# A change to a kernel

A Trainium2 kernel in Tile. Each change is traced through the code before it is run; then its result is given, and at the end why.

## The inputs

From the reference program:

~~~python
kernel_name = 'mk_gnn_resnorm_d2_gnn_r8_8beab9'
~~~

The reference program's inputs, by name, type and shape:

~~~text
x: float32 [6250, 128]
src: int32 [100000]
dst: int32 [100000]
edge_attr_16: float32 [100000, 16]
L0_gnn_W1: float32 [272, 128]
L0_gnn_b1: float32 [128]
L0_gnn_W2: float32 [128, 128]
L0_gnn_b2: float32 [128]
L0_gnn_W3: float32 [256, 128]
L0_gnn_b3: float32 [128]
L0_gnn_W4: float32 [128, 128]
L0_gnn_b4: float32 [128]
L1_gnn_eps: float32 []
L1_gnn_W1: float32 [128, 128]
L1_gnn_b1: float32 [128]
L1_gnn_W2: float32 [128, 128]
L1_gnn_b2: float32 [128]
L1_gnn_gamma: float32 [128]
L1_gnn_beta: float32 [128]
~~~

## The kernel

This version passes the check below. Parts that the changes do not touch are left out, as marked.

~~~python
from contextlib import ExitStack
import concourse.bass as bass
import concourse.tile as tile
from concourse import mybir
from concourse._compat import with_exitstack
F32 = mybir.dt.float32
F16 = mybir.dt.float16
BF16 = mybir.dt.bfloat16
I32 = mybir.dt.int32
AF = mybir.ActivationFunctionType
OP = mybir.AluOpType
AX = mybir.AxisListType
PSUM = bass.MemoryType.PSUM
DRAM = bass.MemoryType.DRAM
N = 6250
E = 100000
D = 128
DE = 16
NB = 49
NS = 196
EP = NS * 512
LO = 32
WS = 96
WT = 72
NQ = 32 * (NS - 1) + WS
RING = 1536
NC = 13
TB = 125
TC = 500
EPS = 1e-5
KW = 5
NW = 1250
NWB = 10
SL = 880
SN = 1776
FAR = 8192
TAIL = 80 * 1279 + SN - SL - E
NJ = 25
CJ = 250
HS = 1024.0
QS = 16.0
TOP = 65000.0
EC = 7168
NEC = EP // EC
def dram_ap(ap, offset, pattern):
    return bass.AP(tensor=ap.tensor, offset=ap.offset + offset, ap=pattern)
@with_exitstack
def gnn_kernel(ctx, tc, xT, x, srcT, dstT, dstF, sd, efT, ef, src, dst,
# ... lines 49 to 51 left out
    cst = ctx.enter_context(tc.tile_pool(name="cst", bufs=1))
    dr = ctx.enter_context(tc.tile_pool(name="dr", bufs=1, space=DRAM))
    zT = cst.tile([128, N], F32, name="zT")
    flag = cst.tile([1, 1], I32, name="flag")
    w23 = cst.tile([128, D], F32, name="w23")
    b23 = cst.tile([3, D], F32, name="b23")
    b1s = cst.tile([3, 4, D], BF16, name="b1s")
    b4s = cst.tile([3, 4, D], BF16, name="b4s")
    c2s = cst.tile([3, 4, D], BF16, name="c2s")
    bs = cst.tile([3, 1, D], BF16, name="bs")
    ones3 = cst.tile([3, 128], BF16, name="ones3")
    PD = dr.tile([N, D], F32, name="PD")
    X1D = dr.tile([N, D], F32, name="X1D")
    def bcast(ap, n, name, pool=cst, parts=128):
        t = pool.tile([parts, n], F32, name=name)
        nc.scalar.dma_start(t, dram_ap(ap, 0, [[0, parts], [1, n]]))
        return t
    def col(ap, name):
        t = cst.tile([128, 1], F32, name=name)
        nc.scalar.dma_start(t, dram_ap(ap, 0, [[1, 128], [1, 1]]))
        return t
    def weight(ap, name, pool=cst):
        t = pool.tile([128, D], F32, name=name)
        nc.scalar.dma_start(t, ap)
        return t
    pi = cst.tile([128, 1], I32, name="pi")
    nc.gpsimd.iota(pi, pattern=[[0, 1]], base=0, channel_multiplier=1)
    ji = cst.tile([128, 128], I32, name="ji")
    nc.gpsimd.iota(ji, pattern=[[1, 128]], base=0, channel_multiplier=0)
    jf = cst.tile([128, 128], F32, name="jf")
    pf = cst.tile([128, 1], F32, name="pf")
    ident = cst.tile([128, 128], F32, name="ident")
    onesf = cst.tile([128, 1], F32, name="onesf")
    epsc = cst.tile([128, 1], F32, name="epsc")
    w1ab = cst.tile([128, 2, D], F32, name="w1ab")
    w3s = cst.tile([128, 2, D], F32, name="w3s")
    epc = cst.tile([128, 1], F32, name="epc")
    ope = cst.tile([128, 1], F32, name="ope")
    shared = {}
    w4s = cst.tile([128, D], F32, name="w4s")
    v1s = cst.tile([128, D], F32, name="v1s")
    v2s = cst.tile([128, D], F32, name="v2s")
    gab = cst.tile([128, D], F32, name="gab")
    beb = cst.tile([128, D], F32, name="beb")
    def split3(tmp, sel, vs, os):
        n = len(vs)
        parts = [tmp.tile([3, D], BF16, name=f"part{n}{i}") for i in range(n)]
        accs = [tmp.tile([3, D], F32, name=f"acc{n}{i}") for i in range(n)]
# ... lines 100 to 112 left out
    def moments(pool, r, nb, m):
        st = pool.tile([128, 4, 6], F32, name="st_")
        mv = pool.tile([128, 4, 2], F32, name="mv")
        for j in range(nb):
            nc.vector.bn_stats(st[:m, j, :], r[:m, j, :])
        for j in range(nb):
            nc.vector.bn_aggr(mv[:m, j, :], st[:m, j, :])
        return mv
    def shift(mv, rs, nb, m):
        nc.vector.scalar_tensor_tensor(mv[:m, :nb, 0], mv[:m, :nb, 0], -1.0, rs[:m, :nb],
                                       op0=OP.mult, op1=OP.mult)
    def normal(dst_t, r, mv, rs, nb, m):
        for j in range(nb):
            nc.scalar.activation(dst_t[:m, j, :], r[:m, j, :], AF.Identity, bias=mv[:m, j, 0:1],
                                 scale=rs[:m, j:j + 1])
    def mlp0(c, wk, ps, sums, degree, h1=None):
        n0 = 512 * c
        n = min(512, N - n0)
        nb, m = (n + 127) // 128, min(128, n)
        xt = wk.tile([128, 512], F32, name="xt_")
        nc.sync.dma_start(xt[:, :n], xT[:, n0:n0 + n])
        xr = wk.tile([128, 4, D], F32, name="xr")
# ... lines 135 to 140 left out
        pu = ps.tile([128, 512], F32, name="mp")
        nc.tensor.matmul(pu[:, :n], w3s[:, 0, :], xt[:, :n], start=True, stop=False)
        nc.tensor.matmul(pu[:, :n], w23, sums(n0, n), start=False, stop=False)
        nc.tensor.matmul(pu[:, :n], bl, dg, start=False, stop=True)
        yield
        yield
        u = wk.tile([128, 512], F32, name="u")
        nc.scalar.activation(u[:, :n], pu[:, :n], AF.Silu, bias=shared["cols"][0])
        yield
        po = ps.tile([128, 4, D], F32, name="mp")
        nc.tensor.matmul(po[:m, :nb, :].rearrange("p a b -> p (a b)"), ones3[:, :m],
                         b4s[:, :nb, :].rearrange("p a b -> p (a b)"), start=True, stop=False)
        for j in range(nb):
            nc.tensor.matmul(po[:m, j, :], u[:, 128 * j:128 * j + m], w4s, start=False, stop=(j == nb - 1))
        yield
        yield
# ... lines 157 to 162 left out
        v = wk.tile([128, 4], F32, name="v_")
        y = wk.tile([128, 4], F32, name="y_")
        q = wk.tile([128, 4], F32, name="q_")
# ... lines 166 to 184 left out
        x1 = wk.tile([128, 4, D], F32, name="u")
        normal(x1, r, mv, y, nb, m)
        nc.scalar.dma_start(X1D[n0:n0 + n, :].rearrange("(a p) f -> p a f", p=m), x1[:m, :nb, :])
        yield
        if h1 is not None:
            b = 4 * c
            nc.scalar.activation(h1[:m, 0, b:b + nb, :], x1[:m, :nb, :], AF.Copy, scale=HS)
        yield
        pt = ps.tile([128, 512], F32, name="mp")
        for j in range(nb):
            nc.tensor.transpose(pt[:, 128 * j:128 * j + m], x1[:m, j, :], ident[:m, :m])
        yield
        if h1 is not None:
            nc.vector.scalar_tensor_tensor(h1[:m, 1, b:b + nb, :], x1[:m, :nb, :], HS,
                                           h1[:m, 0, b:b + nb, :], op0=OP.mult, op1=OP.subtract)
        yield
        zc = zT[:, n0:n0 + n]
        nc.vector.scalar_tensor_tensor(zc, pt[:, :n], ope, zc, op0=OP.mult, op1=OP.add)
    def mlp1(c, wk, ps):
        n0 = TC * c
        n = min(TC, N - n0)
        nb = n // TB
        def view(ap):
            return ap[n0:n0 + n, :].rearrange("(a p) f -> p a f", p=TB)
        xs = wk.tile([TB, 4, D], F32, name="xs")
        nc.sync.dma_start(xs[:, :nb, :], view(X1D))
        yield
        pu = ps.tile([128, 512], F32, name="mu")
        nc.tensor.matmul(pu[:, :n], v1s, zT[:, n0:n0 + n], start=True, stop=True)
        u = wk.tile([128, 512], F32, name="w")
        nc.scalar.activation(u[:, :n], pu[:, :n], AF.Relu, bias=shared["cols"][1])
        yield
        po = ps.tile([TB, 4, D], F32, name="mo")
        nc.tensor.matmul(po[:, :nb, :].rearrange("p a b -> p (a b)"), ones3[:, :TB],
                         c2s[:, :nb, :].rearrange("p a b -> p (a b)"), start=True, stop=False)
        for j in range(nb):
            nc.tensor.matmul(po[:, j, :], u[:, TB * j:TB * (j + 1)], v2s, start=False, stop=(j == nb - 1))
        r = wk.tile([TB, 4, D], F32, name="r")
        nc.vector.tensor_add(r[:, :nb, :], po[:, :nb, :], xs[:, :nb, :])
        mv = moments(wk, r, nb, TB)
        rs = wk.tile([128, 4], F32, name="rs")
# ... lines 226 to 228 left out
        g = wk.tile([TB, 4, D], F32, name="g")
# ... lines 230 to 234 left out
        nc.gpsimd.tensor_tensor(gv, gv, beb[:TB, None, :].to_broadcast([TB, nb, D]), op=OP.add)
        nc.vector.scalar_tensor_tensor(gv, gv, 0.0, xs[:, :nb, :], op0=OP.max, op1=OP.add)
        mv = moments(wk, g, nb, TB)
        rs = wk.tile([128, 4], F32, name="rs")
# ... lines 239 to 241 left out
        y = wk.tile([TB, 4, D], F32, name="y")
# ... lines 243 to 245 left out
    def windows():
        AD = dr.tile([NJ, 128, NB * CJ], F16, name="AD")
        QD = dr.tile([NQ, 2, D], F16, name="QD")
        ED = dr.tile([NEC, 2 * DE, EC], F16, name="ED")
        WD = dr.tile([2 * DE, 2, D], F16, name="WD")
        RD = dr.tile([EP], F16, name="RD")
        lab = cst.tile([128, NWB * 128], F16, name="lab")
        low = cst.tile([128, NWB * 128], F16, name="low")
        nod = cst.tile([128, NWB * 128], F16, name="nod")
        relw = cst.tile([128, NS * 4], F32, name="relw")
        srcs = cst.tile([128, EP // 128], I32, name="srcs")
        ok = cst.tile([128, 32], F32, name="ok")
        with tc.tile_pool(name="tmp", bufs=1) as tmp, tc.tile_pool(name="pro", bufs=3) as pro, \
                tc.tile_pool(name="prop", bufs=3, space=PSUM) as prop:
            nc.sync.dma_start(w1ab, dram_ap(W1, 0, [[D, 128], [128 * D, 2], [1, D]]))
            dshift = []
            for k in (0, 1, 128):
                t = tmp.tile([98, 1024], I32, name=f"dst{k}")
                nc.scalar.dma_start(t, dram_ap(dstF, SL + k, [[1024, 98], [1, 1024]]))
                dshift.append(t)
            dstr, dstn, dstm = dshift
            xts = []
            for k in range(NC):
                n0, n1 = 512 * k, min(512 * (k + 1), N)
                xt = pro.tile([128, 512], F32, name="xt", bufs=NC)
                nc.sync.dma_start(xt[:, :n1 - n0], xT[:, n0:n1])
                xts.append(xt)
            rows3 = [bcast(v, D, f"row{k}", tmp, 3) for k, v in enumerate((b1, b4, c2))]
            wc = tmp.tile([2 * DE, D], F32, name="wc")
            for k in range(2):
                nc.scalar.dma_start(wc[DE * k:DE * (k + 1)], W1[256:272, :])
            nc.scalar.dma_start(srcs, srcT)
            dsts = tmp.tile([128, EP // 128], I32, name="dsts")
            nc.scalar.dma_start(dsts, dstT)
            sbase = tmp.tile([98, 2, 512], I32, name="sbase")
            nc.gpsimd.iota(sbase, pattern=[[32, 2], [0, 512]], base=-LO, channel_multiplier=64)
            tbase = tmp.tile([98, 8, 128], I32, name="tbase")
            nc.gpsimd.iota(tbase, pattern=[[8, 8], [0, 128]], base=-LO, channel_multiplier=64)
            wbase = tmp.tile([128, NS * 4], I32, name="wbase")
# ... lines 285 to 291 left out
            zq = tmp.tile([128, 2, D], F16, name="zq")
            nc.vector.memset(zq, 0.0)
            nc.vector.tensor_scalar(ident, jf, pf, None, op0=OP.is_equal)
            relh = tmp.tile([98, 1024], F16, name="relh")
            nc.vector.tensor_tensor(relh, dstr, sbase.rearrange("p a b -> p (a b)"), op=OP.subtract)
            nc.sync.dma_start(dram_ap(RD, 0, [[1024, 98], [1, 1024]]), relh)
            sel = cst.tile([3, 3], F32, name="sel")
# ... lines 299 to 302 left out
            ws = tmp.tile([2 * DE, 2, D], F16, name="ws")
# ... lines 304 to 306 left out
            for k in range(NC):
                n0, n = 512 * k, min(512, N - 512 * k)
                nb, m = (n + 127) // 128, min(128, n)
                pp = prop.tile([128, 4, D], F32, name="pp")
                for j in range(nb):
                    nc.tensor.matmul(pp[:m, j, :], xts[k][:, 128 * j:128 * j + m], w1ab[:, 0, :],
                                     start=True, stop=True)
                pt = pro.tile([128, 4, D], F32, name="pt")
                if k % 2:
                    nc.vector.tensor_copy(pt[:m, :nb, :], pp[:m, :nb, :])
                else:
                    nc.scalar.activation(pt[:m, :nb, :], pp[:m, :nb, :], AF.Copy)
                nc.sync.dma_start(PD[n0:n0 + n, :].rearrange("(a p) f -> p a f", p=m), pt[:m, :nb, :])
# ... lines 320 to 323 left out
            relt = tmp.tile([98, 1024], F32, name="relt")
            nc.vector.tensor_tensor(relt, dstr, tbase.rearrange("p a b -> p (a b)"), op=OP.subtract)
            inlo = tmp.tile([98, 1024], F32, name="inlo")
            nc.vector.tensor_scalar(inlo, relt, 0.0, None, op0=OP.is_ge)
            inside = tmp.tile([98, 1024], F16, name="inside")
# ... lines 329 to 335 left out
        def pool(name, bufs, stack=main, **k):
            return stack.enter_context(tc.tile_pool(name=name, bufs=bufs, **k))
        fx, wk, ld, ed, ac = pool("fx", 1), pool("wk", 1), pool("ld", 3), pool("ed", 2), pool("ac", 4)
        pmp = pool("pmp", 1, space=PSUM)
        eps_ = pool("eps", 1, psum, space=PSUM)
        h1 = fx.tile([128, 2, NB, D], F16, name="h1")
        sT = fx.tile([128, RING], F32, name="sT")
        qws = [fx.tile([128, 2, 2 * D], F16, name=f"qw{k}") for k in range(3)]
        ohb = [fx.tile([128, 4, WS], F32, name=f"oh{k}") for k in range(2)]
        jh = fx.tile([128, 128, 2], F16, name="jh")
        lh = fx.tile([128, NB * KW, 2], F16, name="lh")
        j5 = fx.tile([128, KW], F16, name="j5")
        oneh = fx.tile([128, 3], F16, name="oneh")
        b3c, c1c, b2c = shared["cols"] = col(b3, "b3c"), col(c1, "c1c"), col(b2, "b2c")
        running = []
        def tick():
            while running:
                try:
                    next(running[0])
                    return
                except StopIteration:
                    running.pop(0)
        def qpart(c):
            n0 = 512 * c
            n = min(512, N - n0)
            nb, m = (n + 127) // 128, min(128, n)
            xq = wk.tile([128, 512], F32, name="xt_")
            nc.sync.dma_start(xq[:, :n], xT[:, n0:n0 + n])
            yield
            yield
            pq = pmp.tile([128, 4, D], F32, name="mp")
            nc.tensor.matmul(pq[:m, :nb, :].rearrange("p a b -> p (a b)"), ones3[:, :m],
                             b1s[:, :nb, :].rearrange("p a b -> p (a b)"), start=True, stop=False)
            for j in range(nb):
                nc.tensor.matmul(pq[:m, j, :], xq[:, 128 * j:128 * j + m], w1ab[:, 1, :], start=False,
                                 stop=(j == nb - 1))
            yield
            yield
            qh = wk.tile([128, 4, 2, D], F16, name="xr")
            nc.scalar.activation(qh[:m, :nb, 0, :], pq[:m, :nb, :], AF.Copy, scale=QS)
            yield
            sq = wk.tile([128, 4, D], F16, name="u")
# ... lines 378 to 384 left out
        def epart(p):
            ew = wk.tile([128, EC // 8], F32, name="xt_")
# ... lines 387 to 389 left out
            eh = wk.tile([128, EC // 8], F16, name="xr")
            nc.scalar.activation(eh, ew, AF.Copy)
            yield
            el = wk.tile([128, EC // 8], F16, name="u")
# ... lines 394 to 399 left out
        def weights():
            nc.sync.dma_start(epc, dram_ap(eps, 0, [[0, 128], [1, 1]]))
            nc.sync.dma_start(w3s, dram_ap(W3, 0, [[D, 128], [128 * D, 2], [1, D]]))
            w2s = wk.tile([128, D], F32, name="u")
# ... lines 404 to 411 left out
            pw = pmp.tile([128, 4, D], F32, name="mp")
            nc.tensor.transpose(pw[:, 0, :], w2s, ident)
            yield
            w2T = wk.tile([128, D], F32, name="xr")
            nc.vector.tensor_copy(w2T, pw[:, 0, :])
            yield
            pw = pmp.tile([128, 4, D], F32, name="mp")
            nc.tensor.matmul(pw[:, 0, :], w2T, w3s[:, 1, :], start=True, stop=True)
            nc.tensor.matmul(pw[:3, 1, :], b2c.to_broadcast([128, 3]), w3s[:, 1, :], start=True, stop=True)
            yield
            nc.vector.tensor_copy(w23, pw[:, 0, :])
            nc.vector.tensor_copy(b23, pw[:3, 1, :])
            yield
            b23r = wk.tile([3, D], F32, name="b23r")
# ... lines 426 to 428 left out
        def degree(n0, n):
            w0 = n0 // KW
            w1 = min(-(-(n0 + n) // KW), NW)
            nw = w1 - w0
            on = ed.tile([128, 104, KW], F16, name="dg", bufs=1)
# ... lines 434 to 436 left out
            pd = pmp.tile([3, 512], F32, name="mp")
            o = n0 - KW * w0
            nc.tensor.matmul(pd[:, :n], oneh, on.rearrange("p a b -> p (a b)")[:, o:o + n],
                             start=True, stop=True)
            yield
            dg = ed.tile([3, 512], BF16, name="dg", bufs=1)
            nc.scalar.activation(dg[:, :n], pd[:, :n], AF.Copy)
            yield bs[:, 0, :], dg[:, :n]
        LD = 2
        held, gts, ohs, pss = {}, {}, {}, {}
        def tiles_of(s):
            return 4 if s < NS - 1 else 2
        def load(q):
            if q * LD >= NS:
                return
            w = 512 * LD
            rb = ld.tile([WS, LD, 512], F16, name="rb")
            nc.sync.dma_start(rb.rearrange("p a b -> p (a b)"), dram_ap(RD, w * q, [[0, WS], [1, w]]))
            st = ld.tile([128, LD, 512], F16, name="st")
            p, o = divmod(w * q, EC)
            nc.sync.dma_start(st[WS:].rearrange("p a b -> p (a b)"), ED[p, :, o:o + w])
            qw = qws[q % 3]
            nc.sync.dma_start(qw[:WS], dram_ap(QD, 32 * LD * q * 2 * D, [[2 * D, WS], [64 * D, LD], [1, 2 * D]]))
            held[q] = qw, st, rb
        def place(s):
            if s >= NS:
                return
            q, k = divmod(s, LD)
            if k == 0:
                load(q + 2)
            qw, st, rb = held[q]
            n = 128 * tiles_of(s)
            nc.vector.tensor_scalar(st[:WS, k, :n], rb[:, k, :n], pf[:WS], None, op0=OP.is_equal)
        def gather(s):
            if s >= NS:
                return
            q, k = divmod(s, LD)
            qw, st, rb = held[q]
            nt = tiles_of(s)
            pm = eps_.tile([128, 4, D], F32, name="pm")
            for t in range(nt):
                for h in range(2):
                    nc.tensor.matmul(pm[:, t, :], st[:, k, 128 * t:128 * t + 128], qw[:, k, D * h:D * (h + 1)],
                                     start=(h == 0), stop=(h == 1))
            gt = ed.tile([128, 4, D], F32, name="gt", bufs=8)
# ... lines 482 to 487 left out
        def message(s):
            if s >= NS:
                return
            nt = tiles_of(s)
            oh = ohb[s % 2]
            nc.vector.tensor_tensor(oh[:, :nt, :WT], jf[:, None, :WT].to_broadcast([128, nt, WT]),
                                    relw[:, 4 * s:4 * s + nt, None].to_broadcast([128, nt, WT]),
                                    op=OP.is_equal)
            ohs[s] = oh
            nc.scalar.activation(gts[s][:, :nt, :], gts[s][:, :nt, :], AF.Silu)
        def gain_edges(s):
            if s < 0 or s >= NS:
                return
            nt = tiles_of(s)
            gt, oh = gts.pop(s), ohs.pop(s)
            ps = eps_.tile([128, WS], F32, name="ps", bufs=2)
            for t in range(nt):
                w = WS if t == 0 else WT
                nc.tensor.matmul(ps[:, 8 * t:8 * t + w], gt[:, t, :], oh[:, t, :w], start=(t == 0),
                                 stop=(t == nt - 1))
            pss[s] = ps
        def keep_edges(s):
            if s < 0 or s >= NS:
                return
            ps, nt = pss.pop(s), tiles_of(s)
            a, b = max(32 * s - LO, 0), min(32 * s - LO + 8 * (nt - 1) + WT, NC * 512)
            while a < b:
                e = min(b, (a // RING + 1) * RING)
                w = slice(a % RING, a % RING + e - a)
                o = a - 32 * s + LO
                nc.vector.tensor_add(sT[:, w], sT[:, w], ps[:, o:o + e - a])
                a = e
        AHEAD = 6
        def prepare():
# ... lines 522 to 524 left out
            nc.vector.memset(zT, 0.0)
            nc.vector.memset(h1[:, :, NB - 1, :], 0.0)
            nc.vector.tensor_copy(jh, ji[:, :, None].to_broadcast([128, 128, 2]))
            li = wk.tile([128, NB, KW], I32, name="u")
            nc.gpsimd.iota(li, pattern=[[1, NB], [NB, KW]], base=0, channel_multiplier=0)
            nc.vector.tensor_copy(
                lh, li.rearrange("p a b -> p (a b)")[:, :, None].to_broadcast([128, NB * KW, 2]))
            nc.vector.tensor_copy(j5, ji[:, :KW])
            nc.vector.memset(oneh, 1.0)
# ... lines 534 to 549 left out
        def step(s, between=()):
            nonlocal nextq, nexte
            if nexte < NEC and s >= 14 * nexte - 28:
                running.append(epart(nexte))
                nexte += 1
            if nextq < NC and s >= 16 * nextq - 30:
                running.append(qpart(nextq))
                nextq += 1
            gather(s + AHEAD)
            message(s)
            tick()
            place(s + AHEAD + 1)
            tick()
            gain_edges(s - 1)
            for f in between:
                f()
            tick()
            keep_edges(s - 1)
            tick()
        with tc.tile_pool(name="tmp2", bufs=1) as tmp:
            firsti = tmp.tile([128, NWB], I32, name="firsti")
            nc.gpsimd.iota(firsti, pattern=[[128 * KW, NWB]], base=0, channel_multiplier=KW)
            basei = tmp.tile([128, NWB], I32, name="basei")
            nc.gpsimd.iota(basei, pattern=[[128 * 80, NWB]], base=-SL, channel_multiplier=80)
            first = tmp.tile([128, NWB], F32, name="first")
            nc.vector.tensor_copy(first, firsti)
            cnt = tmp.tile([128, NWB], F32, name="cnt")
            base = tmp.tile([128, NWB], F32, name="base")
            nc.vector.tensor_copy(base, basei)
            starti = tmp.tile([128, NWB], I32, name="starti")
            kb = tmp.tile([128, NWB, 128, 2], I32, name="kb")
            def search(b):
                dw = tmp.tile([128, SN], I32, name="dw", bufs=2)
                nc.sync.dma_start(dw, dram_ap(dstF, 128 * 80 * b, [[80, 128], [1, SN]]))
                lt = tmp.tile([128, SN], F16, name="kn")
                nc.vector.tensor_scalar(lt, dw, first[:, b:b + 1], 0.0, op0=OP.is_lt, op1=OP.add,
                                        accum_out=cnt[:, b:b + 1])
            def fetch(b):
                nc.vector.tensor_scalar(starti[:, b:b + 1], cnt[:, b:b + 1], base[:, b:b + 1], float(E),
                                        op0=OP.add, op1=OP.min)
                nc.gpsimd.indirect_dma_start(
                    out=kb[:, b].rearrange("p a b -> p (a b)"), out_offset=None, in_=sd,
                    in_offset=bass.IndirectOffsetOnAxis(ap=starti[:, b:b + 1], axis=0))
            kk = {}
            def keys(b):
                if not kk:
                    kk["n"] = tmp.tile([128, NWB, 128], F32, name="kn")
                    kk["l"] = tmp.tile([128, NWB, 128], F32, name="dw", bufs=2)
                    kk["h"] = tmp.tile([128, NWB, 128], I32, name="dw", bufs=2)
                kn, hi, kl = kk["n"], kk["h"], kk["l"]
                src_, dst_ = kb[:, b:b + 5, :, 0], kb[:, b:b + 5, :, 1]
                n5, h5, l5 = kn[:, b:b + 5], hi[:, b:b + 5], kl[:, b:b + 5]
                nc.vector.tensor_scalar(h5, src_, 7, None, op0=OP.logical_shift_right)
                nc.vector.scalar_tensor_tensor(l5, h5, -128.0, src_, op0=OP.mult, op1=OP.add)
                nc.vector.tensor_tensor(n5, dst_, first[:, b:b + 5, None].to_broadcast([128, 5, 128]),
                                        op=OP.subtract)
            def label(b):
                kn, hi = kk["n"], kk["h"]
                nc.vector.scalar_tensor_tensor(kn[:, b:b + 5], kn[:, b:b + 5], float(NB), hi[:, b:b + 5],
                                               op0=OP.mult, op1=OP.add)
            def turn(o, k):
                for b, nb in ((0, 4), (4, 4), (8, 2)):
                    pk = pmp.tile([128, 4, D], F32, name="mp")
                    for i in range(nb):
                        nc.tensor.transpose(pk[:, i, :], k[:, b + i, :], ident)
                    yield
                    yield
                    nc.vector.tensor_scalar(o[:, 128 * b:128 * (b + nb)],
                                            pk[:, :nb, :].rearrange("p a b -> p (a b)"), 2047.0, -1.0,
                                            op0=OP.min, op1=OP.max)
                    yield
            def finish_keys():
                yield from turn(low, kk["l"])
                yield from turn(nod, kk["n"])
                label(0)
                yield
                label(5)
                yield
                yield from turn(lab, kk["n"])
            running.append(weights())
            for b in range(NWB + 1):
                fs = []
                if b < NWB:
                    fs.append(lambda: search(b))
                if b > 0:
                    fs.append(lambda: fetch(b - 1))
                step(b, fs)
            S0 = NWB + 1
            step(S0, [lambda: keys(0), lambda: keys(5)])
            running.append(finish_keys())
            S0 += 1
            while running:
                step(S0)
                S0 += 1
        ap_ = pool("ap", 2, late)
        aps = pool("aps", 2, late, space=PSUM)
        A = {}
        def two(t, n):
            return t[:, None, :, :].to_broadcast([128, 5, n, 2])
        def key(t, w, n):
            v = t[:, w:w + 10].rearrange("p (g two) -> p g two", two=2)
            return v[:, :, None, :].to_broadcast([128, 5, n, 2])
        hot = {}
        def onehots(b):
            ol = ed.tile([128, 5, 128, 2], F16, name="ol")
            nc.vector.tensor_tensor(ol, two(jh, 128), key(low, 10 * b, 128), op=OP.is_equal)
            tick()
            ob = ed.tile([128, 5, NB * KW, 2], F16, name="ob")
            nc.vector.tensor_tensor(ob, two(lh, NB * KW), key(lab, 10 * b, NB * KW), op=OP.is_equal)
            hot[b] = ol, ob
        def count(b, i):
            j, bi = divmod(b, 5)
            if bi == 0 and i == 0:
                A[j] = ap_.tile([128, NB, CJ], F16, name="A")
            ol, ob = hot[b]
            pa = aps.tile([128, 2, 256], F32, name="pa")
            for k in range(2):
                nc.tensor.matmul(pa[:, k, :NB * KW], ol[:, i, :, k], ob[:, i, :, k], start=True, stop=True)
            o = 50 * bi + 10 * i
            nc.scalar.activation(
                A[j][:, :, o:o + 10].rearrange("p h (w k) -> p h w k", k=KW),
                pa[:, :, :NB * KW].rearrange("p w (h k) -> p h w k", k=KW), AF.Copy)
        gains = []
        def dense(pd, k, blocks, at, i0, i1):
            nb = len(blocks)
            for i in range(i0, min(i1, nb)):
                for h in range(2):
                    nc.tensor.matmul(pd[:, k, :], h1[:, h, blocks[i], :], at(blocks[i]),
                                     start=(i == 0 and h == 0), stop=(i == nb - 1 and h == 1))
        def gain(pd, j, nj):
            def f():
                z = zT[:, CJ * j:CJ * (j + nj)]
                nc.vector.scalar_tensor_tensor(z, pd[:, :nj, :].rearrange("p a b -> p (a b)"), 1.0 / HS, z,
                                               op0=OP.mult, op1=OP.add)
            gains.append(f)
        def drain(k=0):
            while len(gains) > k:
                gains.pop(0)()
        def row_items(j, nb):
            pd = []
            items = []
            for i in range(0, nb, 4):
                def f(i=i):
                    if i == 0:
                        drain(1)
                        pd.append(pmp.tile([128, 2, CJ], F32, name="pd", bufs=2))
                    dense(pd[0], 0, range(nb), lambda b: A[j][:, b, :], i, i + 4)
                    if i + 4 >= nb:
                        gain(pd[0], j, 1)
                items.append((j, f))
            return items
        def col_items(blocks, ready):
            items = []
            n = len(blocks) * CJ
            for j in range(0, ready, 2):
                nj = min(2, ready - j)
                at = []
                def g(j=j, nj=nj, at=at):
                    at.append(ac.tile([128, 2, 4, CJ], F16, name="at"))
                    nc.sync.dma_start(
                        at[0].rearrange("p a b c -> p a (b c)")[:, :nj, :n],
                        AD[j:j + nj, :, blocks[0] * CJ:blocks[0] * CJ + n].rearrange("a p b -> p a b"))
                def f(j=j, nj=nj, at=at):
                    drain(1)
                    pd = pmp.tile([128, 2, CJ], F32, name="pd", bufs=2)
                    for k in range(nj):
                        dense(pd, k, blocks, lambda b: at[0][:, k, b - blocks[0], :], 0, 4)
                    gain(pd, j, nj)
                items.append((g, f))
            return items
        rowq, colq, loaded, units, storeq = [], [], [], [], []
        done = dict(c=0, built=0)
        def dense_work(k):
            while k > 0 and (rowq or colq or loaded):
                while colq and len(loaded) < 4:
                    g, f = colq.pop(0)
                    g()
                    loaded.append(f)
                if rowq:
                    rowq.pop(0)[1]()
                    k -= 1
                elif loaded:
                    loaded.pop(0)()
                    k -= 2
        def stored(j):
            nb = min(4 * done["c"], NB)
            for b in range(nb, NB, 8):
                def f(b=b):
                    w = slice(b * CJ, min(b + 8, NB) * CJ)
                    nc.sync.dma_start(AD[j][:, w], A[j].rearrange("p a b -> p (a b)")[:, w])
                storeq.append(f)
            rowq.extend(row_items(j, nb))
            done["built"] = j + 1
        def store(n):
            while storeq and n > 0:
                storeq.pop(0)()
                n -= 1
        def finish(c):
            store(len(storeq))
            done["c"] = c + 1
            colq.extend(col_items(range(4 * c, min(4 * c + 4, NB)), done["built"]))
        def chunk(c):
            def sums(n0, n):
                return sT[:, n0 % RING:n0 % RING + n]
            def run():
                yield from mlp0(c, wk, pmp, sums, degree, h1)
                nc.vector.memset(sums(512 * c, 512), 0.0)
                finish(c)
            running.append(run())
        PACE, RATE = 0.85, 1.6
        nbatch, c, credit = 0, 0, 0.0
        for s in range(S0, NS + 1):
            if c < NC - 1 and 32 * (s - 1) - LO >= 512 * (c + 1):
                chunk(c)
                c += 1
            work = [drain, lambda: store(1)]
            k = min(len(units), 5)
            if nbatch < 125 and nbatch < PACE * (s - S0 + 1):
                work.append(lambda b=nbatch: onehots(b))
                units.extend((nbatch, i) for i in range(5))
                nbatch += 1
            credit = min(credit + RATE, 3.0)
            nd = max(int(credit), -(-len(rowq) // 5))
            credit -= nd
            for x_ in range(max(k, nd)):
                def f(x_=x_):
                    if x_ < k:
                        b, i = units.pop(0)
                        if b % 5 == 0 and i == 0:
                            store(len(storeq))
                            dense_work(sum(r[0] <= b // 5 - 2 for r in rowq))
                        count(b, i)
                        if b % 5 == 4 and i == 4:
                            stored(b // 5)
                    if x_ < nd:
                        dense_work(1)
                work.append(f)
            step(s, work)
        late.close()
        psum.close()
        chunk(NC - 1)
        while running:
            tick()
        dense_work(1000)
        drain()
        good = wk.tile([128, 32], F32, name="good")
        nc.vector.tensor_scalar(good, ok, TOP * TOP, None, op0=OP.is_le)
        tot = wk.tile([128, 4], F32, name="tot")
        nc.vector.tensor_copy(tot[:, :3], ok[:, :3])
        nc.vector.reduce_sum(tot[:, 3:4], good, axis=AX.X)
        p1 = pmp.tile([128, 512], F32, name="mp")
        nc.tensor.matmul(p1[:1, :4], onesf, tot, start=True, stop=True)
        for k, v in enumerate((E, EP, E, 128 * 32)):
            nc.vector.tensor_scalar(tot[:1, k:k + 1], p1[:1, k:k + 1], float(v), None, op0=OP.is_equal)
        nc.vector.tensor_mul(tot[:1, 0:2], tot[:1, 0:2], tot[:1, 2:4])
        nc.vector.tensor_mul(flag, tot[:1, 0:1], tot[:1, 1:2])
        main.close()
    def last():
        with tc.tile_pool(name="tk", bufs=3) as wk, tc.tile_pool(name="tp", bufs=2, space=PSUM) as ps:
            run = []
            for c in range(NC):
                run.append(mlp1(c, wk, ps))
                for g in list(run):
                    if next(g, run) is run:
                        run.remove(g)
            while run:
                for g in list(run):
                    if next(g, run) is run:
                        run.remove(g)
    TE = 125
    def general():
        AD = dr.tile([N + 128, 132], F32, name="AD")
        with tc.tile_pool(name="gn", bufs=1) as gn, tc.tile_pool(name="gps", bufs=1, space=PSUM) as gps:
            low = gn.tile([128, 128], F32, name="low")
            nc.vector.tensor_scalar(low, jf, pf, None, op0=OP.is_lt)
            dump = gn.tile([128, 1], F32, name="dump")
            nc.vector.tensor_scalar(dump, pf, float(N), None, op0=OP.add)
            w1c = gn.tile([DE, D], F32, name="w1c")
            nc.sync.dma_start(w1c, W1[256:272, :])
            zr = gn.tile([125, 51, 132], F32, name="zr")
            def scatter(layer):
                nc.vector.memset(zr, 0.0)
                nc.sync.dma_start(AD[0:N, :].rearrange("(p a) f -> p a f", p=125), zr[:, :50, :])
                nc.sync.dma_start(AD[N:N + 125, :], zr[:, 0, :])
                nc.sync.dma_start(AD[N + 125:N + 128, :], zr[:3, 0, :])
                with tc.For_i(0, E, TE) as e:
                    si = gn.tile([TE, 1], I32, name="si")
                    nc.sync.dma_start(si, src[bass.ds(e, TE)])
                    di = gn.tile([TE, 1], I32, name="di")
                    nc.sync.dma_start(di, dst[bass.ds(e, TE)])
                    dib = gn.tile([TE, TE], I32, name="dib")
                    nc.sync.dma_start(dib, dst[bass.ds(e, TE)].rearrange("e o -> o e").to_broadcast([TE, TE]))
                    df = gn.tile([TE, 1], F32, name="df")
                    nc.vector.tensor_copy(df, di)
                    same = gn.tile([TE, TE], F32, name="same")
                    nc.vector.tensor_scalar(same, dib, df, None, op0=OP.is_equal)
                    sl = gn.tile([TE, TE], F32, name="sl")
                    before = gn.tile([TE, 1], F32, name="before")
                    nc.vector.scalar_tensor_tensor(sl, same, 1.0, low[:TE, :TE], op0=OP.mult, op1=OP.mult,
                                                   accum_out=before)
                    first = gn.tile([TE, 1], F32, name="first")
                    nc.vector.tensor_scalar(first, before, 0.0, None, op0=OP.is_equal)
                    to = gn.tile([TE, 1], F32, name="to")
                    nc.vector.tensor_sub(to, df, dump[:TE])
                    toi = gn.tile([TE, 1], I32, name="toi")
                    nc.vector.scalar_tensor_tensor(toi, to, first, dump[:TE], op0=OP.mult, op1=OP.add)
                    m = gn.tile([TE, 132], F32, name="m")
                    nc.vector.memset(m, 1.0)
                    g = gn.tile([TE, D], F32, name="g_")
                    nc.gpsimd.indirect_dma_start(
                        out=g, out_offset=None, in_=PD if layer == 0 else X1D,
                        in_offset=bass.IndirectOffsetOnAxis(ap=si, axis=0))
                    if layer == 0:
                        g2 = gn.tile([TE, D], F32, name="g2")
# ... lines 864 to 866 left out
                        et = gn.tile([DE, TE], F32, name="et")
                        nc.sync.dma_start(et, ef[bass.ds(e, TE), :].rearrange("e f -> f e"))
                        pr = gps.tile([TE, D], F32, name="pr")
                        nc.tensor.matmul(pr, et, w1c, start=True, stop=True)
                        nc.vector.tensor_add(g, g, pr)
                        nc.vector.tensor_add(g, g, g2)
                        nc.scalar.activation(m[:, :D], g, AF.Silu)
                    else:
                        nc.vector.tensor_copy(m[:, :D], g)
                    pc = gps.tile([TE, 132], F32, name="pc")
                    nc.tensor.matmul(pc, same, m, start=True, stop=True)
                    old = gn.tile([TE, 132], F32, name="old")
                    nc.gpsimd.indirect_dma_start(
                        out=old, out_offset=None, in_=AD,
                        in_offset=bass.IndirectOffsetOnAxis(ap=toi, axis=0))
                    nc.vector.tensor_add(old, old, pc)
                    nc.gpsimd.indirect_dma_start(
                        out=AD, out_offset=bass.IndirectOffsetOnAxis(ap=toi, axis=0),
                        in_=old, in_offset=None)
                for b in range(NB):
                    n0 = 128 * b
                    m_ = min(128, N - n0)
                    ar = gn.tile([128, 132], F32, name="ar")
                    nc.sync.dma_start(ar[:m_], AD[n0:n0 + m_, :])
                    pt = gps.tile([128, 128], F32, name="ptr")
                    nc.tensor.transpose(pt[:, :m_], ar[:m_, :D], ident[:m_, :m_])
                    if layer == 0:
                        nc.vector.tensor_copy(sT[:, n0:n0 + m_], pt[:, :m_])
                    else:
                        nc.vector.tensor_add(zT[:, n0:n0 + m_], zT[:, n0:n0 + m_], pt[:, :m_])
                    if layer == 0:
                        pg = gps.tile([1, 128], F32, name="pg")
                        nc.tensor.transpose(pg[:, :m_], ar[:m_, D:D + 1], ident[:m_, :m_])
                        nc.vector.tensor_copy(deg[:, n0:n0 + m_], pg[:, :m_])
            deg = gn.tile([1, N], F32, name="deg")
            sT = gn.tile([128, N], F32, name="sT")
            QG = dr.tile([N, D], F32, name="QG")
            b1b = bcast(b1, D, "b1b", gn)
            for b in range(NB):
                n0 = 128 * b
                m_ = min(128, N - n0)
                xb = gn.tile([128, 128], F32, name="xb")
                nc.sync.dma_start(xb[:, :m_], xT[:, n0:n0 + m_])
                pq = gps.tile([128, D], F32, name="pc")
                nc.tensor.matmul(pq[:m_], xb[:, :m_], w1ab[:, 1, :], start=True, stop=True)
                qb = gn.tile([128, D], F32, name="qb")
                nc.vector.tensor_add(qb[:m_], pq[:m_], b1b[:m_])
# ... lines 914 to 916 left out
            for c in range(NC):
                for _ in mlp0(c, gn, gps, lambda n0, n: sT[:, n0:n0 + n],
                              lambda n0, n: [(b23[:1], deg[:, n0:n0 + n])]):
                    pass
            scatter(1)
        last()
    with tc.manual_schedule():
        windows()
        last()
    rv = nc.values_load(flag[0:1, 0:1], min_val=0, max_val=1)
    with tc.If(rv == 0):
        general()
def build(nc, shapes):
    args = [nc.dram_tensor(n, s, d, kind="ExternalInput").ap() for n, s, d in shapes]
    args.append(nc.dram_tensor("out_0_dram", (N, D), F32, kind="ExternalOutput").ap())
    with tile.TileContext(nc) as tc:
        gnn_kernel(tc, *args)
def lay_out(i):
# ... lines 935 to 937 left out
    def padded(a, n, v):
        return np.concatenate([a, np.full(n, v, a.dtype)])
    pad = EP - E
    efT = np.concatenate([ef.T, np.zeros((DE, pad), ef.dtype)], axis=1)
# ... lines 942 to 948 left out
    for n in ("W1", "b1", "W2", "b2", "W3", "b3", "W4", "b4"):
        a.append((n, c(i["L0_gnn_" + n])))
    a.append(("eps", np.asarray(i["L1_gnn_eps"]).reshape(1)))
    for n in ("W1", "b1", "W2", "b2", "gamma", "beta"):
        a.append(("L1_" + n, c(i["L1_gnn_" + n])))
    return a
def kernel(**inputs):
    import concourse.bacc as bacc
    from concourse.bass_utils import run_bass_kernel_spmd
    arrays = lay_out(inputs)
    nc = bacc.Bacc("TRN2", target_bir_lowering=False, num_devices=1)
    build(nc, [(n, a.shape, mybir.dt.from_np(a.dtype)) for n, a in arrays])
    r = run_bass_kernel_spmd(nc, [dict(arrays)], core_ids=[0])
    return r.results[0]["out_0_dram"]
~~~

## The check

Each version is built for the chip and then run in the instruction-level simulator with its race detector on. The run must end, and the outputs must be finite and agree with the reference within bounds. A version can fail by a data race, a semaphore race, a deadlock, NaN or inf, wrong values, a read of memory that it has not written, or a refusal by the build. The simulator fills memory that was never written with NaN and refuses most reads of bytes that still belong to an earlier tile. Tile gives a tile its slot at its first write; tiles of one tag take their slots in the order in which the code first writes them, while other ready work may be reordered; a deadlock over slots is found when the kernel is built.

## Change 1, to the kernel above

~~~diff
--- before.py
+++ after.py
@@ -670,12 +670,6 @@
                 A[j][:, :, o:o + 10].rearrange("p h (w k) -> p h w k", k=KW),
                 pa[:, :, :NB * KW].rearrange("p w (h k) -> p h w k", k=KW), AF.Copy)
         gains = []
-        def dense(pd, k, blocks, at, i0, i1):
-            nb = len(blocks)
-            for i in range(i0, min(i1, nb)):
-                for h in range(2):
-                    nc.tensor.matmul(pd[:, k, :], h1[:, h, blocks[i], :], at(blocks[i]),
-                                     start=(i == 0 and h == 0), stop=(i == nb - 1 and h == 1))
         def gain(pd, j, nj):
             def f():
                 z = zT[:, CJ * j:CJ * (j + nj)]
@@ -685,69 +679,75 @@
         def drain(k=0):
             while len(gains) > k:
                 gains.pop(0)()
-        def row_items(j, nb):
-            pd = []
-            items = []
-            for i in range(0, nb, 4):
-                def f(i=i):
-                    if i == 0:
-                        drain(1)
-                        pd.append(pmp.tile([128, 2, CJ], F32, name="pd", bufs=2))
-                    dense(pd[0], 0, range(nb), lambda b: A[j][:, b, :], i, i + 4)
-                    if i + 4 >= nb:
-                        gain(pd[0], j, 1)
-                items.append((j, f))
-            return items
-        def col_items(blocks, ready):
-            items = []
+        def pair(pd, k, b, at, first, last):
+            for h in range(2):
+                nc.tensor.matmul(pd[:, k, :], h1[:, h, b, :], at, start=(first and h == 0), stop=(last and h == 1))
+        def row(j, nb):
+            drain(1)
+            pd = pmp.tile([128, 2, CJ], F32, name="pd", bufs=2)
+            for b in range(nb):
+                pair(pd, 0, b, A[j][:, b, :], b == 0, b == nb - 1)
+                if b == nb - 1:
+                    gain(pd, j, 1)
+                yield
+        def column(j, nj, blocks):
+            store(j + nj - 1)
             n = len(blocks) * CJ
-            for j in range(0, ready, 2):
-                nj = min(2, ready - j)
-                at = []
-                def g(j=j, nj=nj, at=at):
-                    at.append(ac.tile([128, 2, 4, CJ], F16, name="at"))
-                    nc.sync.dma_start(
-                        at[0].rearrange("p a b c -> p a (b c)")[:, :nj, :n],
-                        AD[j:j + nj, :, blocks[0] * CJ:blocks[0] * CJ + n].rearrange("a p b -> p a b"))
-                def f(j=j, nj=nj, at=at):
-                    drain(1)
-                    pd = pmp.tile([128, 2, CJ], F32, name="pd", bufs=2)
-                    for k in range(nj):
-                        dense(pd, k, blocks, lambda b: at[0][:, k, b - blocks[0], :], 0, 4)
-                    gain(pd, j, nj)
-                items.append((g, f))
-            return items
+            at = ac.tile([128, 2, 4, CJ], F16, name="at")
+            nc.sync.dma_start(at.rearrange("p a b c -> p a (b c)")[:, :nj, :n],
+                              AD[j:j + nj, :, blocks[0] * CJ:blocks[0] * CJ + n].rearrange("a p b -> p a b"))
+            yield
+            drain(1)
+            pd = pmp.tile([128, 2, CJ], F32, name="pd", bufs=2)
+            for k in range(nj):
+                for i, b in enumerate(blocks):
+                    pair(pd, k, b, at[:, k, i, :], i == 0, b == blocks[-1])
+                    if k == nj - 1 and b == blocks[-1]:
+                        gain(pd, j, nj)
+                    yield
         rowq, colq, loaded, units, storeq = [], [], [], [], []
         done = dict(c=0, built=0)
-        def dense_work(k):
-            while k > 0 and (rowq or colq or loaded):
-                while colq and len(loaded) < 4:
-                    g, f = colq.pop(0)
-                    g()
-                    loaded.append(f)
-                if rowq:
-                    rowq.pop(0)[1]()
+        now = [None, None]
+        def dense(k):
+            while k > 0:
+                while colq and len(loaded) + (now[1] is not None and now[0] == NJ) < 4:
+                    g = colq.pop(0)
+                    next(g)
+                    loaded.append(g)
+                if now[1] is None:
+                    if rowq:
+                        now[:] = rowq.pop(0)
+                    elif loaded:
+                        now[:] = NJ, loaded.pop(0)
+                    else:
+                        return
+                if next(now[1], now) is now:
+                    now[1] = None
+                else:
                     k -= 1
-                elif loaded:
-                    loaded.pop(0)()
-                    k -= 2
         def stored(j):
             nb = min(4 * done["c"], NB)
-            for b in range(nb, NB, 8):
+            for b in range(nb, NB, PIECE):
                 def f(b=b):
-                    w = slice(b * CJ, min(b + 8, NB) * CJ)
+                    w = slice(b * CJ, min(b + PIECE, NB) * CJ)
                     nc.sync.dma_start(AD[j][:, w], A[j].rearrange("p a b -> p (a b)")[:, w])
-                storeq.append(f)
-            rowq.extend(row_items(j, nb))
+                storeq.append((j, f))
+            if nb:
+                rowq.append((j, row(j, nb)))
             done["built"] = j + 1
-        def store(n):
-            while storeq and n > 0:
-                storeq.pop(0)()
+        def store(j, n=1000):
+            while storeq and n > 0 and storeq[0][0] <= j:
+                storeq.pop(0)[1]()
                 n -= 1
+        def release(j):
+            store(j)
+            while (rowq and rowq[0][0] <= j) or (now[1] is not None and now[0] <= j):
+                dense(1)
         def finish(c):
-            store(len(storeq))
             done["c"] = c + 1
-            colq.extend(col_items(range(4 * c, min(4 * c + 4, NB)), done["built"]))
+            blocks = range(4 * c, min(4 * c + 4, NB))
+            for j in range(0, done["built"], 2):
+                colq.append(column(j, min(2, done["built"] - j), blocks))
         def chunk(c):
             def sums(n0, n):
                 return sT[:, n0 % RING:n0 % RING + n]
@@ -756,33 +756,33 @@
                 nc.vector.memset(sums(512 * c, 512), 0.0)
                 finish(c)
             running.append(run())
-        PACE, RATE = 0.85, 1.6
+        def unit():
+            b, i = units.pop(0)
+            if b % 5 == 0 and i == 0:
+                release(b // 5 - 2)
+            count(b, i)
+            if b % 5 == 4 and i == 4:
+                stored(b // 5)
+        PIECE, PACE, RATE, MOST = 8, 0.85, 8, 12
         nbatch, c, credit = 0, 0, 0.0
         for s in range(S0, NS + 1):
             if c < NC - 1 and 32 * (s - 1) - LO >= 512 * (c + 1):
                 chunk(c)
                 c += 1
-            work = [drain, lambda: store(1)]
+            work = [drain, lambda: store(NJ, 1)]
             k = min(len(units), 5)
             if nbatch < 125 and nbatch < PACE * (s - S0 + 1):
                 work.append(lambda b=nbatch: onehots(b))
                 units.extend((nbatch, i) for i in range(5))
                 nbatch += 1
-            credit = min(credit + RATE, 3.0)
-            nd = max(int(credit), -(-len(rowq) // 5))
+            credit = min(credit + RATE - (k if k else 0) * 0.0, MOST)
+            nd = int(credit)
             credit -= nd
-            for x_ in range(max(k, nd)):
-                def f(x_=x_):
-                    if x_ < k:
-                        b, i = units.pop(0)
-                        if b % 5 == 0 and i == 0:
-                            store(len(storeq))
-                            dense_work(sum(r[0] <= b // 5 - 2 for r in rowq))
-                        count(b, i)
-                        if b % 5 == 4 and i == 4:
-                            stored(b // 5)
-                    if x_ < nd:
-                        dense_work(1)
+            for i in range(5):
+                def f(i=i):
+                    if i < k:
+                        unit()
+                    dense(nd * (i + 1) // 5 - nd * i // 5)
                 work.append(f)
             step(s, work)
         late.close()
@@ -790,7 +790,7 @@
         chunk(NC - 1)
         while running:
             tick()
-        dense_work(1000)
+        dense(10000)
         drain()
         good = wk.tile([128, 32], F32, name="good")
         nc.vector.tensor_scalar(good, ok, TOP * TOP, None, op0=OP.is_le)
~~~

### Trace

1. The diff, hunk by hunk.
 - The old `dense(pd, k, blocks, at, i0, i1)` is removed. It issued matmuls into a `pd` bank from `h1` and A or `at`.
 - `row_items`/`col_items` become generators `row` and `column`, with a helper `pair`. They touch tag `pd` (PSUM, bufs=2), tag `at` (pool `ac`, bufs 4), DRAM `AD`, `A[j]`, `h1` and `gains`.
 - `dense_work` becomes `dense(k)` with a cursor `now`. It touches `rowq`, `colq`, `loaded`.
 - `stored`/`store` now carry a tag j. `release(j)` is new. `finish` no longer flushes the stores.
 - The step loop has five slots calling `unit()` and `dense(...)`. RATE is 8 pairs and MOST is 12. The row-backlog term is gone.
 - The tail calls `dense(10000)`.

2. Names and control. `pair` has parameters named `first` and `last`, local to it, so the later call to `last()` is untouched. No remaining line calls the old `dense` signature or `dense_work`. `next(now[1], now) is now` is true only on exhaustion, since both generators yield None. `now[:] = rowq.pop(0)` receives the 2-tuple `(j, row(j, nb))`. `now[:] = NJ, loaded.pop(0)` stores 25. Can a generator be re-entered? `dense` is called from the work closures, from `release` and at the tail. `next(g)` on a column calls `store`, whose closures issue a DMA, and later `drain`, whose closures issue a vector op, `pair` and `gain`. None of them calls `dense`, so no nesting occurs.

3. Slots of tag `at`. The first write is the DMA inside `next(g)`. Loading runs while `len(loaded) + (now[1] is not None and now[0] == NJ) < 4`.
 - Start: loaded 0, no column active, so four loads fill slots 0 to 3.
 - Then one is popped: loaded 3 plus active 1 is 4, so no load happens while its matmuls are being issued.
 - On exhaustion `now[1] = None` and the loop returns to the load test with 3 loaded. The fifth tile takes the slot of the finished one, whose last matmul is already in program order.
 - With a row active, four may be loaded, none half read.
 A fifth DMA therefore never waits for an instruction written after it on this tag.

4. Slots of tag `pd`, two. Each generator runs `drain(1)` before `pmp.tile`, and its first `pair` follows with no yield between. Trip 1: gains 0, pd0; after its last pair gains has 1. Trip 2: `drain(1)` leaves 1, pd1 is written; gains reaches 2. Trip 3: `drain(1)` issues gain 0, then the third pd takes slot 0, whose reader is issued. Could two bodies be open at once, so that a third pd is needed? `now` holds one body, and it is replaced only when `now[1] is None`. A loaded column stops at its first yield, before `drain(1)` and `pmp.tile`. Two slots suffice.

5. Accumulation in `pd`. A row writes `pd[:, 0, :]`, with start at b==0,h==0 and stop at b==nb-1,h==1. With nb=40 that is 80 matmuls in one group. A column with nj=2 runs k=0 over all blocks and then k=1, in one bank of 2*250*4 = 2000 bytes. The Trainium skill (PSUM) says a start clears written-bits over the bank, not data, so k=1's start spares the finished k=0 sums. The groups are not interleaved. Pauses at yields let other matmuls run, but those go to `mp`, `pm`, `ps`, `pa`, which are other tiles and thus other banks. For c=12 the blocks are `range(48, 49)`: b is first and last at once, h=0 starts and h=1 stops, reading `at[:, k, 0, :]`. The gain is appended only at k == nj-1 and the last block, after the final matmul of the pair.

6. Coverage of the sum. `stored(j)` takes nb = 4*done and rows cover blocks 0..nb-1. `finish(c)` sets done to c+1 and adds columns for every j < built, blocks 4c..4c+3. If j is built with done=3, the row covers 0..11, and finish(3) onwards covers 12..48. If done is 0, `if nb:` skips the row and columns cover everything. Each (j, block) is used once. `h1` blocks 4c.. are written in `mlp0` before `finish(c)` runs, because `yield from` completes first. With built=3 the columns are (0,2),(2,1), and the odd one reads only k=0, which its DMA filled.

7. `AD` before reading. `finish` no longer flushes, so may a column load an unstored A? `column` begins with `store(j + nj - 1)`, default n=1000, which pops while `storeq[0][0] <= j`. `storeq` is appended in rising j, so everything through j+nj-1 is issued before the load DMA. The pieces from nb in steps of 8 reach block 48. Blocks 4c.. are at or above the nb of any j already built, so the bytes are written. The issue order in the code gives the dependence through the DRAM tile, which the framework turns into a semaphore wait; queue order is not relied on.

8. Slots of `A`, two. `count` allocates `A[j]` at b=5j, i=0. Before it, `release(j-2)` runs `store(j-2)` and then loops `dense(1)` while a row with index <= j-2 is queued or active. For j=0 or 1 the argument is negative, `now[1] is not None` guards the comparison, and the loop is skipped. Middle trip j=10: suppose a column is active (now[0]=25) and rowq[0] is row 8. Each `dense(1)` advances the column by one pair, at most 8, then takes row 8 since rows precede loaded columns. After row 8's last pair `now[1]` is still the generator with now[0]=8, so one more `dense(1)` clears it. The loop terminates, all readers of A[8] precede the first write of A[10], and no slot cycle forms.

9. `late.close()` frees the A pool. Can a row or store for A remain afterwards? The exact S0 depends on yields in omitted parts of `weights`, `qpart` and `epart`. The printed ones put the drain of `running` near s=25. Batch 124 needs 124 < 0.85*(s-S0+1), so s-S0 = 145, s about 170, and its units run at 171. `stored(24)` then has nb about 40. About 25 steps remain, at 8 pairs each, 200 pairs; at most 8 pairs of an active column and the tail of row 23 come first. Row 24 is complete by about s=178. If S0 were as late as 35, about 15 steps give 120 pairs, still enough for 44. Stores: at most a few pieces, one per step via `store(NJ, 1)`, and `release(23-1)` has already flushed the earlier ones. What stays after the close is columns, whose tiles live in `ac` and `pmp` of main.

10. Loop arithmetic. `nd` is 8 each step; `nd*(i+1)//5 - nd*i//5` gives 1,2,1,2,2, total 8. `k` and `nd` are captured late, but `step(s, work)` runs the closures in the same trip. `unit()` runs at most min(len(units),5) times, and only `unit` pops `units`, so no empty pop. The total work is 25*49 = 1225 pairs, so `dense(10000)` drains everything: it returns only when `rowq` and `loaded` are empty, and `colq` was just moved into `loaded`. `drain()` then issues the last gains before `main.close()`.

11. Weighing. Operands and shapes of the matmuls and DMAs are those of the kernel before the change, on legal memories. The order of fp32 additions into `zT` shifts only by rounding. The riskiest new access is the `AD` load without the flush in `finish`, closed by `store(j + nj - 1)`; next is a late row of A after `late.close()`, closed by the remaining step budget. The residual doubt is S0 and the omitted lines. The forecast is that the version passes.

Verdict before the run: it passes the check (chance of passing: 91 in 100).

### Result

The version passed the check.

## Why change 1 passed

A near version deadlocked:

~~~text
DeadlockException: Deadlock detected!
Tile pa_10162 (needed by I-10163, InstMatmult from kernel.py::667) is waiting for a slot of tag 'pa' (without tag= or offset=, a tile's tag is its name) of pool 'aps' (bufs=2); all of that tag's slots are held by pa_10148, pa_10154.
Tile at_10095 (needed by I-10096, InstDMACopy from kernel.py::697) is waiting for a slot of tag 'at' (without tag= or offset=, a tile's tag is its name) of pool 'ac' (bufs=4); all of that tag's slots are held by at_10014, at_9849, at_9851, at_9853.
If the tiles on a line above must be live at the same time, raise bufs= for their tag or give some of them another tag.
[cut]
~~~

From that version to this one:

~~~diff
--- before.py
+++ after.py
@@ -711,5 +711,5 @@
         def dense(k):
             while k > 0:
-                while colq and len(loaded) < 4:
+                while colq and len(loaded) + (now[1] is not None and now[0] == NJ) < 4:
                     g = colq.pop(0)
                     next(g)
~~~

The place most easily broken is the load test in `dense`. `ac` holds four `at` slots, and a column that has left `loaded` still reads its tile through up to eight `pair` calls, spread over many `dense` calls. The line `while colq and len(loaded) + (now[1] is not None and now[0] == NJ) < 4:` counts that half-read column. Three waiting and one active make four, so the next load is written only after the active column's last matmul.

The near version tested only `len(loaded) < 4`. With one column active and three waiting, it ran `next(g)` and issued a fifth `at` DMA ahead of the matmuls that would free a slot. The message shows this: `at_10095` waits while `at_10014`, `at_9849`, `at_9851` and `at_9853` hold all four slots. One of the four is likely the active column's tile. The `pa` line is likely the other side of the same stall: `count` matmuls also stand in the code between the paused column's pairs.

The deciding rule, from the check and the message, is that a tile takes its slot at its first write, in code order, so under `manual_schedule` a first write must not precede the code that frees its slot where that code needs, directly or not, work written after the first write on its engine. In the kernel before the change, the column item `f` issued all its matmuls in one call, so no load could fall between them. The other reuses are kept by `drain(1)` for `pd`, `release(b // 5 - 2)` for `A`, and `store(j + nj - 1)` before the `AD` load.

On a chip. No chip run of this version is shown, and a pass in the simulator leaves that open.

The trace in hindsight. The forecast was right. Step 3 decided it: it counted the `at` slots with a column active (3 loaded plus 1 active is 4) and closed on the very term that the near version lacks. Step 11 ranks the `AD` load as riskiest; the near run points to step 3's place instead. Recounting gives 2000 bytes for the `pd` bank, 1225 pairs, shares of 1, 2, 1, 2, 2, and 145 steps to the last batch, as the trace has them. Step 9 rested on an estimated S0, since `weights`, `qpart` and `epart` are partly left out; the pass settles that doubt for this build.

To carry over. When a work item that was issued in one call becomes a generator that can pause, count the tile it still reads against `bufs` in the test that admits the next load, not only the items still waiting in the list.
